# A change to a kernel

A Trainium2 kernel in Tile. Each change is traced through the code before it is run; then its result is given, and at the end why.

## The inputs

From the reference program:

~~~python
kernel_name = 'mk_seq_postln_d2_jaxref_r8_07a1cf'
~~~

The reference program's inputs, by name, type and shape:

~~~text
L0_attn_x: float32 [2, 1024, 128]
L0_attn_mask: bool [256, 256]
L0_attn_Wq: float32 [128, 128]
L0_attn_Wk: float32 [128, 128]
L0_attn_Wv: float32 [128, 128]
L0_attn_Wout: float32 [128, 128]
L0_ffn_wqkv: float32 [2, 128, 1536]
L0_ffn_q_scale: float32 [2, 64]
L0_ffn_k_scale: float32 [2, 64]
L0_ffn_wo: float32 [2, 512, 128]
L0_ffn_ln_g: float32 [2, 128]
L0_ffn_ln_b: float32 [2, 128]
L0_ffn_w1: float32 [2, 128, 682]
L0_ffn_b1: float32 [2, 682]
L0_ffn_w2: float32 [2, 341, 128]
L0_ffn_b2: float32 [2, 128]
L1_attn_Wq: float32 [2, 128, 128]
L1_attn_Wk: float32 [128, 128]
L1_attn_Wv: float32 [128, 128]
L1_attn_Wo: float32 [128, 256]
L1_ffn_gate_w: float32 [128, 8]
L1_ffn_fc_w: float32 [8, 128, 512]
L1_ffn_proj_w: float32 [8, 512, 128]
~~~

## The kernel

This version passes the check below. Parts that the changes do not touch are left out, as marked.

~~~python
from contextlib import ExitStack
import concourse.bass as bass
import concourse.tile as tile
from concourse import mybir
from concourse._compat import with_exitstack
F32 = mybir.dt.float32
AF = mybir.ActivationFunctionType
ALU = mybir.AluOpType
AX = mybir.AxisListType
P = 128
B = 2
T = 1024
D = 128
NBLK = 2
NT = 4
EPS = 1e-5
MASKED = -1.0e30
C_ID, C_SH, C_CARRY, C_BAND, C_BAND0, C_CAUSAL, C_REV, C_ONE, C_SEL = (
    0, 128, 256, 384, 512, 640, 768, 776, 777,
)
C_ALL = 777 + 8 * 128
@with_exitstack
def transformer_kernel(ctx: ExitStack, tc: tile.TileContext, a, out):
    nc = tc.nc
    blocks = [(b, hf) for hf in range(NBLK) for b in range(B)]
    cp = ctx.enter_context(tc.tile_pool(name="const", bufs=1))
    xp = ctx.enter_context(tc.tile_pool(name="x", bufs=3))
    sp = ctx.enter_context(tc.tile_pool(name="small", bufs=3))
    psum = {}
    def big(name):
        return psum["b"].tile([P, 1024], F32, tag="big", name=name)
    def acc_bank(name):
        return psum["1"].tile([P, 512], F32, tag="acc", name=name)
    def one_bank(name):
        return psum["1"].tile([P, 512], F32, tag="one", name=name)
    cst = cp.tile([P, C_ALL], F32, name="cst")
    nc.sync.dma_start(cst[:, :C_BAND], a["cst"][:, :C_BAND])
    x = {}
    for b, hf in blocks:
        x[b, hf] = xp.tile([P, NT, D], F32, tag=f"x{b}{hf}", name=f"x0_{b}{hf}")
    for hf in range(NBLK):
# ... lines 42 to 44 left out
    wa = cp.tile([P, 4, D], F32, name="wa")
    for n, w in enumerate(("Wq", "Wk", "Wv", "Wout")):
        nc.scalar.dma_start(wa[:, n, :], a[w])
    for hf in range(NBLK):
# ... lines 49 to 57 left out
    causal = cst[:, C_CAUSAL : C_CAUSAL + P]
    revidx = cst[:, C_REV : C_REV + 8]
    onerow = cst[:, C_ONE : C_ONE + 1]
    neghalf = cp.tile([P, 1], F32, name="neghalf")
    nc.vector.memset(neghalf, -0.5)
    def transpose_tiles(ps, src, n):
        for i in range(n):
            nc.tensor.transpose(ps[:, i * P : (i + 1) * P], src(i), ident)
    def norm_factors(y, n):
        st = sp.tile([P, n, 6], F32, tag="ln_st", name="ln_st")
        mv = sp.tile([P, n, 2], F32, tag="ln_mv", name="ln_mv")
        rs = sp.tile([P, n], F32, tag="ln_rs", name="ln_rs")
        for i in range(n):
            nc.vector.bn_stats(st[:, i, :], y[:, i, :])
        for i in range(n):
            nc.vector.bn_aggr(mv[:, i, :], st[:, i, :])
        nc.gpsimd.tensor_scalar_add(rs, mv[:, :, 1], EPS)
        nc.gpsimd.tensor_tensor(rs, rs, neghalf.to_broadcast([P, n]), ALU.pow)
        return mv, rs
    def norm_apply(o, y, factors, n):
        mv, rs = factors
        for i in range(n):
            nc.vector.tensor_scalar(
                o[:, i, :], y[:, i, :], mv[:, i, 0:1], rs[:, i : i + 1], ALU.subtract, ALU.mult
            )
    def layernorm(o, y, n):
        norm_apply(o, y, norm_factors(y, n), n)
    AHEAD = 7
    def first_attention(pool, pool2, psm):
        def ring(name):
            return psm.tile([P, 512], F32, tag="ring", bufs=7, name=name)
        def acc_tile(name):
            return psm.tile([P, 512], F32, tag="aa", bufs=1, name=name)
        UNITS, LATE = 16, 16 + AHEAD
        vps, kts = [], []
        for n in range(3):
            kt = pool.tile([P, T], F32, name=f"kTb{n}")
# ... lines 95 to 97 left out
        for n in range(4):
            qm = pool.tile([P, 512], F32, name=f"qm{n}")
            nc.vector.memset(qm, 0.0)
            qms.append(qm)
        for b in range(B):
            vp = pool.tile([P, 8, 16, 32], F32, name=f"vp{b}")
            nc.gpsimd.memset(vp, 1.0)
            vps.append(vp)
        xTs, zs, alls, qs = {}, {}, {}, {}
        def heads(tile):
            return tile.rearrange("(h r) t -> h r t", r=32)
        def prepare_x(b, hf):
            if hf == 0:
                xTs[b] = pool2.tile([P, T], F32, tag="xT", name=f"xT{b}", bufs=1)
                zs[b] = pool2.tile([P, 8, D], F32, tag="z", name=f"z{b}", bufs=1)
                alls[b] = [
                    pool.tile([P, T], F32, tag=f"all{n}", name=f"all{n}{b}") for n in range(2)
                ]
            ps = ring("ps_xT")
            transpose_tiles(ps, lambda i: x[b, hf][:, i, :], 4)
            part = xTs[b][:, hf * 512 : (hf + 1) * 512]
            (nc.vector.tensor_copy if hf else nc.scalar.copy)(part, ps)
        def project(b, hf, n):
            ps = ring("ps_qk")
            part = slice(hf * 512, (hf + 1) * 512)
            nc.tensor.matmul(ps, wa[:, n, :], xTs[b][:, part], start=True, stop=True)
            if n == 0:
                nc.scalar.activation(alls[b][n][:, part], ps, AF.Copy, scale=8.0 ** -0.5)
            else:
                nc.vector.tensor_copy(alls[b][n][:, part], ps)
        def spread(u):
# ... lines 129 to 137 left out
            for hf, q in enumerate((qa, qb)):
                qs[2 * u + hf] = pool2.tile([P, 512], F32, tag="q", name=f"q{u}{hf}", bufs=5)
                nc.gpsimd.tensor_copy(qs[2 * u + hf], q)
        def prepare_values(b, hf):
            ps = ring("ps_v")
            for i in range(4):
                t = hf * 4 + i
                nc.tensor.matmul(
                    ps[:, i * P : (i + 1) * P], xTs[b][:, t * P : (t + 1) * P], wa[:, 2, :],
                    start=True, stop=True,
                )
            nc.vector.tensor_copy(
                vps[b][:, hf * 4 : hf * 4 + 4, :, 0:8].rearrange("p t h d -> p (t h) d"),
                ps.rearrange("p (n d) -> p n d", d=8),
            )
        mxs, nms = {}, {}
        def max_score(m, h, j):
            q, k = qms[m % 4], kts[m // 2 % 3]
            if h == 0 and j == 0:
                mxs[m] = pool2.tile([P, 4, 4, 2], F32, tag="mx", name=f"mx{m}")
            qt, kh, head = h // 4, h // 2 % 2, 2 * (h % 2) + j
            s = ring("s_max")
            nc.tensor.matmul(
                s, q[32 * head : 32 * head + 32, qt * P : (qt + 1) * P],
                k[32 * head : 32 * head + 32, kh * 512 : (kh + 1) * 512],
                start=True, stop=True,
            )
            mx = mxs[m]
            return lambda: nc.vector.reduce_max(mx[:, head, qt, kh : kh + 1], s, axis=AX.X)
        def max_row(m):
            nm = pool2.tile([P, 16], F32, tag="nm", name=f"nm{m}")
            nc.vector.tensor_reduce(
                nm, mxs.pop(m).rearrange("p h t k -> p (h t) k"), AX.X, ALU.max, negate=True
            )
            nms[m] = nm
        def max_shift(m):
            ps = ring("ps_nm")
            nc.tensor.transpose(ps[:16, :P], nms.pop(m), ident)
            row = pool2.tile([16, P], F32, tag="row", name=f"row{m}")
            nc.vector.tensor_copy(row, ps[:16, :P])
            nc.sync.dma_start(
                heads(qs[m])[:, 8:9, :].rearrange("h r (t c) -> h r t c", c=P), row
            )
        prs, accs, avs = {}, {}, {}
        def exp_score(m, h, j):
            q, k = qs[m], kts[m // 2 % 3]
            kt, head = h // 2, 2 * (1 - h % 2) + j
            if h % 2 == 0 and j == 0:
                prs[m, kt] = pool2.tile([P, 4, 512], F32, tag="pr", name="pr", bufs=5)
            s = ring("s_exp")
            nc.tensor.matmul(
                s, k[32 * head : 32 * head + 32, kt * P : (kt + 1) * P],
                q[32 * head : 32 * head + 32, :], start=True, stop=True,
            )
            pr = prs[m, kt]
            return lambda: nc.scalar.activation(pr[:, head, :], s, AF.Exp)
        def values(m, kt):
            b, g = divmod(m // 2, 4)
            if kt == 0:
                accs[m] = acc_tile("av")
            pr = prs.pop((m, kt))
            for h in range(4):
                nc.tensor.matmul(
                    accs[m][32 * h : 32 * h + 32, :], vps[b][:, kt, 4 * g + h, :], pr[:, h, :],
                    start=(kt == 0), stop=(kt == 7),
                )
            if kt == 7:
                avs[m] = pool2.tile([P, 512], F32, tag="av", name="av")
                nc.scalar.copy(avs[m], accs.pop(m))
        def divide(m):
# ... lines 208 to 213 left out
            rd = sp.tile([P, 4, 4], F32, tag="rd", name="rd")
# ... lines 215 to 223 left out
        def finish_z(b, hf):
            if hf == 0:
                zTs[b] = pool2.tile([P, T], F32, tag="xT", name=f"zT{b}", bufs=1)
            ps = ring("ps_zT")
            transpose_tiles(ps, lambda i: zs[b][:, hf * 4 + i, :], 4)
            part = zTs[b][:, hf * 512 : (hf + 1) * 512]
            (nc.vector.tensor_copy if hf else nc.scalar.copy)(part, ps)
        def finish_out(b, hf):
# ... lines 232 to 238 left out
            y = xp.tile([P, NT, D], F32, tag="y", bufs=2, name=f"y{b}{hf}")
# ... lines 240 to 243 left out
            xn = xp.tile([P, NT, D], F32, tag=f"x{b}{hf}", name=f"x1_{b}{hf}")
            layernorm(xn, y, NT)
            x[b, hf] = xn
        also = {}
        def at(step, f, *args):
            also.setdefault(step, []).append((f, args))
        prepares = [(prepare_x, 0), (prepare_x, 1)]
# ... lines 251 to 255 left out
        for hf in range(2):
# ... lines 257 to 268 left out
        for hf in range(2):
            prepare_values(0, hf)
        stream = []
        for t in range(LATE + 16 * UNITS):
            m, h = divmod(t, 16)
            me, he = divmod(t - LATE, 16)
            pair_m = [(t, max_score, m, h, j) for j in range(2)] if m < UNITS else []
            pair_e = [(t, exp_score, me, he, j) for j in range(2)] if 0 <= me < UNITS else []
            stream += pair_m + pair_e if h % 2 == 0 else pair_e + pair_m
        LAG = 2
        due = [(LATE + 16 * m + 2 * kt + 1 + LAG, m, kt) for m in range(UNITS) for kt in range(8)]
        i = 0
        while i < len(stream) or due or also:
            t = stream[i][0] if i < len(stream) else 10 ** 6
            for group in (4, 3):
                part = stream[i : i + group]
                i += len(part)
                for consume in [f(*args) for _, f, *args in part]:
                    consume()
            t = stream[i][0] if i < len(stream) else 10 ** 6
            n_done = 0
            while due and due[0][0] <= t and (n_done == 0 or i >= len(stream)):
                _, m, kt = due.pop(0)
                values(m, kt)
                n_done += 1
                if i >= len(stream) and kt == 7:
                    break
            last = due[0][0] if due else 10 ** 6
            for step in sorted(also):
                if step <= min(t, last):
                    for f, args in also.pop(step):
                        f(*args)
    HID = 341
    CH = [(0, 128), (128, 128), (256, 85)]
    def load_local(pool, layer):
# ... lines 304 to 307 left out
        ):
            w[name] = pool.tile(shape, F32, tag=f"{name}{layer}", name=f"{name}_{layer}")
# ... lines 310 to 328 left out
    def local_layers(pool, pool2, psl, ws, tab):
        def double(name):
            return psl.tile([P, 1024], F32, tag="d", bufs=3, name=name)
        def single(name):
            return psl.tile([P, 512], F32, tag="s", bufs=2, name=name)
        x_in = dict(x)
        tabls = []
        for layer in range(2):
            tabl = tab if layer else pool.tile([P, 8, 2, 2, 64], F32, name="tabl0")
# ... lines 338 to 344 left out
        for n in range(5):
            v = pool.tile([P, 8, 65], F32, name=f"vb{n}")
            nc.gpsimd.memset(v[:, :, 64:65], 1.0)
            vbufs.append(v)
        for n in range(5):
            vhbufs.append(pool.tile([P, 8, 65], F32, name=f"vh{n}"))
        N = 32
        tiles = [(layer, b, t) for layer in range(2) for t in range(8) for b in range(B)]
        hTs, x1s, lasts, st = {}, {}, {}, [{} for _ in range(N)]
        def head(layer, b, hf):
            xb = x[b, hf]
            hT = pool2.tile([P, 513], F32, tag="hT", name="hT", bufs=4)
            ps = single("ps_hT")
            transpose_tiles(ps, lambda i: xb[:, i, :], NT)
            nc.scalar.copy(hT[0:64, 0:512], ps[0:64, :])
            nc.vector.tensor_copy(hT[64:128, 1:513], ps[64:128, :])
            if hf == 0:
                nc.gpsimd.memset(hT[64:128, 0:1], 0.0)
            else:
                nc.gpsimd.tensor_copy(hT[64:128, 0:1], hTs[layer, b, 0][64:128, 512:513])
            hTs[layer, b, hf] = hT
            x1s[layer, b, hf] = xp.tile([P, NT, D], F32, tag=f"x{b}{hf}", name=f"xl_{b}{hf}")
        ffs = {}
        def ff_shift(layer, b, hf):
# ... lines 369 to 376 left out
            else:
                lasts[layer, b] = pool2.tile([P, 64], F32, tag="last", name="last", bufs=4)
                nc.gpsimd.tensor_copy(lasts[layer, b], x1[:, 3, 64:128])
            h = pool2.tile([P, NT, D], F32, tag="h", name="h")
# ... lines 381 to 383 left out
        def ff_norm(layer, b, hf):
            f, w = ffs[layer, b, hf], ws[layer]
            norm_apply(f["h"], f["h"], f["ln"], NT)
            ps = single("ps_hn")
            transpose_tiles(ps, lambda i: f["h"][:, i, :], NT)
            hnT = pool2.tile([P, 512], F32, tag="hnT", name="hnT")
            nc.scalar.activation(hnT, ps, AF.Identity, scale=w["lng"], bias=w["lnb"])
            xb2 = pool2.tile([P, NT, D], F32, tag="xb2", name="xb2", bufs=2)
            nc.gpsimd.tensor_add(xb2, x1s[layer, b, hf], w["b2"].unsqueeze(1).to_broadcast([P, NT, D]))
            f["hnT"], f["xb2"], f["mts"] = hnT, xb2, []
        def ff_in(layer, b, hf, c):
# ... lines 395 to 402 left out
            gl = pool2.tile([P, 512], F32, tag="gl", name="gl", bufs=1)
            nc.scalar.activation(gl[:m], ps[:m, 512:], AF.Gelu, bias=w["b1"][:m, 1, c : c + 1])
            mt = pool2.tile([P, 512], F32, tag=f"mt{c}", name=f"mt{c}", bufs=1)
# ... lines 406 to 409 left out
        def ff_out(layer, b, hf):
            f, w = ffs.pop((layer, b, hf)), ws[layer]
            ps = single("ps_w2")
            for i in range(NT):
                for c, (c0, m) in enumerate(CH):
                    nc.tensor.matmul(
                        ps[:, i * P : (i + 1) * P], f["mts"][c][:m, i * P : (i + 1) * P],
                        w["w2"][:m, c, :], start=(c == 0), stop=(c == 2),
                    )
            x2 = xp.tile([P, NT, D], F32, tag=f"x{b}{hf}", name=f"xf_{b}{hf}")
            nc.vector.tensor_add(x2, ps.rearrange("p (t d) -> p t d", d=D), f["xb2"])
            x[b, hf] = x2
        def last_norm(b, hf):
            y = xp.tile([P, NT, D], F32, tag="y", bufs=2, name=f"yl{b}{hf}")
            nc.gpsimd.tensor_add(y, x[b, hf], x_in[b, hf])
            xn = xp.tile([P, NT, D], F32, tag=f"x{b}{hf}", name=f"x2_{b}{hf}")
            layernorm(xn, y, NT)
            x[b, hf] = xn
        def project(n):
            layer, b, t = tiles[n]
            s, w = st[n], ws[layer]
            s["hT"] = hTs[layer, b, t // NT][:, t % NT * P : (t % NT + 1) * P]
            ps = double("ps_qk2")
            for k in (1, 0):
                nc.tensor.matmul(
                    ps[:, k * 512 : (k + 1) * 512], s["hT"], w["wqkv"][:, k * 512 : (k + 1) * 512],
                    start=True, stop=True,
                )
            s["raw"] = pool2.tile([P, 1024], F32, tag="raw", name="raw", bufs=2)
            s["t1"] = pool2.tile([P, 2, 8, 64], F32, tag="t1", name="t1", bufs=3)
            for k in (1, 0):
                nc.scalar.copy(s["raw"][:, k * 512 : (k + 1) * 512], ps[:, k * 512 : (k + 1) * 512])
            for k in (1, 0):
                nc.vector.tensor_mul(
                    s["t1"][:, k], ps[:, k * 512 : (k + 1) * 512].rearrange("p (h d) -> p h d", d=64),
                    tabls[layer][:, t, 0, k, :].unsqueeze(1).to_broadcast([P, 8, 64]),
                )
            s["sq"] = pool2.tile([P, 1024], F32, tag="sq", name="sq", bufs=1)
            nc.scalar.activation(s["sq"], s["raw"], AF.Square)
            s["t2"] = pool2.tile([P, 2, 8, 64], F32, tag="t2", name="t2", bufs=2)
            raw4 = s["raw"].rearrange("p (n h d) -> p n h d", n=2, d=64)
            for lo, hi in ((0, 32), (32, 0)):
                nc.gpsimd.tensor_mul(
                    s["t2"][:, :, :, lo : lo + 32],
                    raw4[:, :, :, hi : hi + 32],
                    tabls[layer][:, t, 1, :, lo : lo + 32].unsqueeze(2).to_broadcast([P, 2, 8, 32]),
                )
        def project_v(n):
            layer, b, t = tiles[n]
            s = st[n]
            ps = single("ps_v2")
            nc.tensor.matmul(ps, s["hT"], ws[layer]["wqkv"][:, 1024:1536], start=True, stop=True)
            s["v"], s["vh"] = vbufs[n % 5], vhbufs[n % 5]
            s["v_ps"] = ps
        def keep_v(n):
            layer, b, t = tiles[n]
            s = st[n]
            nc.scalar.copy(s["v"][:, :, 0:64], s.pop("v_ps").rearrange("p (h d) -> p h d", d=64))
            if t:
                nc.sync.dma_start(s["vh"][0:64], st[n - 2]["v"][64:128])
            else:
                nc.gpsimd.memset(s["vh"][0:64], 0.0)
            nc.sync.dma_start(s["vh"][64:128], s["v"][0:64])
        def rotate(n):
            s = st[n]
            rn = s["rn"] = pool2.tile([P, 16], F32, tag="rn", name="rn", bufs=4)
            nc.vector.reduce_sum(rn, s.pop("sq").rearrange("p (h d) -> p h d", d=64), axis=AX.X)
            nc.gpsimd.tensor_scalar_max(rn, rn, 1e-24)
            nc.gpsimd.tensor_tensor(rn, rn, neghalf.to_broadcast([P, 16]), ALU.pow)
        def rotate_sum(n):
            s = st[n]
            rot = s["rot"] = s["t1"].rearrange("p n h d -> p (n h d)")
            nc.vector.tensor_add(rot, rot, s.pop("t2").rearrange("p n h d -> p (n h d)"))
        def scale_k(n):
            s = st[n]
            k = s["t1"][:, 1]
            nc.gpsimd.tensor_mul(k, k, s["rn"][:, 8:16].unsqueeze(2).to_broadcast([P, 8, 64]))
        def transpose_qk(n):
            layer, b, t = tiles[n]
            s = st[n]
            ps = double("ps_rot")
            transpose_tiles(ps, lambda j: s["rot"][:, j * P : (j + 1) * P], 8)
            s["qT"] = pool2.tile([P, 4, P], F32, tag="qT2", name="qT2", bufs=1)
            kT = s["kT"] = pool2.tile([P, 4, 192], F32, tag="kT2", name="kT2", bufs=4)
            nc.scalar.copy(kT[:, :, 64:192], ps[:, 512:].rearrange("p (c k) -> p c k", c=4))
            nc.scalar.copy(s["qT"].rearrange("p c q -> p (c q)"), ps[:, :512])
            if t:
                nc.gpsimd.tensor_copy(kT[:, :, 0:64], st[n - 2]["kT"][:, :, 128:192])
            else:
                nc.gpsimd.memset(kT[:, :, 0:64], 0.0)
        def scores(n):
            layer, b, t = tiles[n]
            s = st[n]
            ps = double("ps_sim")
            psv = ps.rearrange("p (r c k) -> p r c k", r=2, k=P)
            for c in range(4):
                for win in range(2):
                    for r in range(2):
                        nc.tensor.matmul(
                            psv[64 * win : 64 * win + 64, r, c, :],
                            s["qT"][64 * r : 64 * r + 64, c, 64 * win : 64 * win + 64],
                            s["kT"][64 * r : 64 * r + 64, c, 64 * win : 64 * win + P],
                            start=True, stop=True,
                        )
            pm = s["pm"] = pool2.tile([P, 8, P], F32, tag="pm", name="pm", bufs=2)
            for r in range(2):
                nc.vector.tensor_add(
                    pm[:, 4 * r : 4 * r + 4, :], psv[:, r],
                    (band0 if t == 0 else band).unsqueeze(1).to_broadcast([P, 4, P]),
                )
            nb = s["nb"] = pool2.tile([P, 8], F32, tag="nb", name="nb", bufs=2)
            nc.vector.tensor_reduce(nb, pm, AX.X, ALU.max)
            nb3 = nb.rearrange("p (r c) -> p r c", r=2)
            nc.vector.scalar_tensor_tensor(
                nb3, nb3, -1.0, s["rn"][:, 0:8].rearrange("p (c r) -> p r c", r=2), ALU.mult, ALU.mult
            )
        def exps(n):
            s = st[n]
            for k in range(8):
                head = 2 * (k % 4) + k // 4
                nc.scalar.activation(
                    s["pm"][:, k, :], s["pm"][:, k, :], AF.Exp,
                    scale=s["rn"][:, head : head + 1], bias=s["nb"][:, k : k + 1],
                )
        def transpose_p(n):
            s = st[n]
            ps = double("ps_pT")
            transpose_tiles(ps, lambda k: s["pm"][:, k, :], 8)
            pT = s["pT"] = pool2.tile([P, 8, P], F32, tag="pT", name="pT", bufs=1)
            nc.scalar.copy(pT.rearrange("p n q -> p (n q)"), ps)
        def outputs(n):
            s = st[n]
            ps = s["po"] = double("ps_o")
            for r in range(2):
                for c in range(4):
                    for win in range(2):
                        nc.tensor.matmul(
                            ps[64 * win : 64 * win + 64, r * 512 + c * 65 : r * 512 + (c + 1) * 65],
                            s["pT"][:, 4 * r + c, 64 * win : 64 * win + 64],
                            s["v" if win else "vh"][:, 2 * c + r, :],
                            start=True, stop=True,
                        )
        def divide(n):
            s = st[n]
            po = s.pop("po").rearrange("p (r x) -> p r x", r=2)[:, :, :260].rearrange(
                "p r (c d) -> p r c d", d=65
            )
            rs = sp.tile([P, 2, 4], F32, tag="rs", name="rs", bufs=4)
            nc.vector.reciprocal(rs, po[:, :, :, 64])
            o = s["o"] = pool2.tile([P, 4, 2, 64], F32, tag="o", name="o", bufs=2)
            nc.vector.tensor_mul(
                o.rearrange("p c r d -> p r c d"), po[:, :, :, 0:64],
                rs.unsqueeze(3).to_broadcast([P, 2, 4, 64]),
            )
        def transpose_o(n):
            s = st[n]
            ps = single("ps_oT")
            transpose_tiles(ps, lambda c: s["o"][:, c].rearrange("p r d -> p (r d)"), 4)
            oT = s["oT"] = pool2.tile([P, 4, P], F32, tag="oT", name="oT", bufs=1)
            nc.scalar.copy(oT.rearrange("p c q -> p (c q)"), ps)
        def add_out(n):
            layer, b, t = tiles[n]
            s = st[n]
            ps = single("ps_wo")
            for c in range(4):
                nc.tensor.matmul(
                    ps[:, :D], s["oT"][:, c, :], ws[layer]["wo"][:, c, :], start=(c == 0), stop=(c == 3)
                )
            s["wo_ps"] = ps
        def add_x(n):
            layer, b, t = tiles[n]
            nc.vector.tensor_add(
                x1s[layer, b, t // NT][:, t % NT, :], st[n].pop("wo_ps")[:, :D],
                x[b, t // NT][:, t % NT, :],
            )
        more = {}
        def at(step, f, *args):
            more.setdefault(step, []).append((f, args))
        for layer in range(2):
# ... lines 589 to 600 left out
        for hf in range(NBLK):
            for b in range(B):
                head(0, b, hf)
        def run(f, n):
            if 0 <= n < N:
                f(n)
        for step in range(N + 9):
            run(scale_k, step - 1)
            run(transpose_qk, step - 2)
            run(transpose_p, step - 3)
            run(project, step)
            run(scores, step - 2)
            run(transpose_o, step - 4)
            run(outputs, step - 3)
            run(exps, step - 2)
            run(rotate, step)
            run(project_v, step)
            run(divide, step - 3)
            run(add_out, step - 4)
            run(rotate_sum, step)
            run(add_x, step - 4)
            run(keep_v, step)
            for f, args in more.pop(step, ()):
                f(*args)
        assert not more
    def second_attention(pool, pool2, wc, woc, cs):
        kTs = {b: pool.tile([P, T], F32, name=f"kTc{b}") for b in range(B)}
        vs = {b: pool.tile([P, 8, D], F32, name=f"vc{b}") for b in range(B)}
        for b, hf in blocks:
            xb = x[b, hf]
            ps = one_bank("ps_xTc")
            transpose_tiles(ps, lambda i: xb[:, i, :], NT)
            xT = pool2.tile([P, 512], F32, tag="xTc", name="xTc")
            nc.scalar.copy(xT, ps)
            y = xp.tile([P, NT, D], F32, tag="y", bufs=2, name=f"yc{b}{hf}")
            for i in range(NT):
                t = hf * NT + i
                ps = big("ps_qkv")
                nc.tensor.matmul(
                    ps[:, :512], xT[:, i * P : (i + 1) * P], wc, start=True, stop=True
                )
                nc.scalar.copy(vs[b][:, t, :], ps[:, 384:512])
                q4 = ps[:, :384].rearrange("p (n s d) -> p n s d", n=3, s=2)
                t1 = pool2.tile([P, 3, 2, 64], F32, tag="t1c", name="t1c")
                t2 = pool2.tile([P, 3, 2, 64], F32, tag="t2c", name="t2c")
                nc.vector.tensor_mul(
                    t1.rearrange("p n s d -> p (n s) d"),
                    q4.rearrange("p n s d -> p (n s) d"),
                    cs[:, t, 0, :].unsqueeze(1).to_broadcast([P, 6, 64]),
                )
                nc.vector.tensor_mul(
                    t2.rearrange("p n s d -> p (n s) d"),
                    q4.rearrange("p n s d -> p (n s) d"),
                    cs[:, t, 1, :].unsqueeze(1).to_broadcast([P, 6, 64]),
                )
                rot = pool2.tile([P, 3, 2, 64], F32, tag="rotc", name="rotc")
                nc.gpsimd.tensor_sub(rot[:, :, 0, :], t1[:, :, 0, :], t2[:, :, 1, :])
                nc.gpsimd.tensor_add(rot[:, :, 1, :], t1[:, :, 1, :], t2[:, :, 0, :])
                ps = one_bank("ps_rotc")
                transpose_tiles(ps, lambda n: rot[:, n].rearrange("p s d -> p (s d)"), 3)
                qT = pool2.tile([P, 2, P], F32, tag="qTc", name="qTc")
                nc.scalar.activation(
                    qT.rearrange("p n q -> p (n q)"), ps[:, :256], AF.Copy, scale=float(D) ** -0.5
                )
                nc.vector.tensor_copy(kTs[b][:, t * P : (t + 1) * P], ps[:, 256:384])
                n_k = (t + 1) * P
                pc = pool2.tile([P, 2, T], F32, tag="pc", name="pc")
                sums = sp.tile([P, 2], F32, tag="sumc", name="sumc")
                nmx = sp.tile([P, 2], F32, tag="nmxc", name="nmxc")
                for n in range(2):
                    ps = big("ps_sc")
                    for k0 in range(0, n_k, 512):
                        k1 = min(k0 + 512, n_k)
                        nc.tensor.matmul(
                            ps[:, k0:k1], qT[:, n, :], kTs[b][:, k0:k1], start=True, stop=True
                        )
                    nc.vector.tensor_add(ps[:, n_k - P : n_k], ps[:, n_k - P : n_k], causal)
                    nc.vector.tensor_reduce(
                        nmx[:, n : n + 1], ps[:, :n_k], AX.X, ALU.max, negate=True
                    )
                    nc.scalar.activation(
                        pc[:, n, :n_k], ps[:, :n_k], AF.Exp,
                        bias=nmx[:, n : n + 1], accum_out=sums[:, n : n + 1],
                    )
                nc.vector.reciprocal(sums, sums)
                pT = pool2.tile([P, 8, 2, P], F32, tag="pTc", name="pTc")
                for k0 in range(0, t + 1, 4):
                    k1 = min(k0 + 4, t + 1)
                    ps = big("ps_pTc")
                    transpose_tiles(
                        ps,
                        lambda j: pc[:, j % 2, (k0 + j // 2) * P : (k0 + j // 2 + 1) * P],
                        2 * (k1 - k0),
                    )
                    copy = nc.scalar.copy if k0 else nc.vector.tensor_copy
                    copy(
                        pT[:, k0:k1].rearrange("p k n q -> p (k n q)"), ps[:, : 256 * (k1 - k0)]
                    )
                ot = acc_bank("ps_oc")
                for kt in range(t + 1):
                    nc.tensor.matmul(
                        ot[:, :256], vs[b][:, kt, :], pT[:, kt].rearrange("p n q -> p (n q)"),
                        start=(kt == 0), stop=(kt == t),
                    )
                oT = pool2.tile([P, 2, P], F32, tag="oTc", name="oTc")
                nc.scalar.copy(oT.rearrange("p n q -> p (n q)"), ot[:, :256])
                ps = one_bank("ps_woc")
                for n in range(2):
                    nc.tensor.matmul(
                        ps[:, n * P : (n + 1) * P], oT[:, n, :], woc[:, n, :],
                        start=True, stop=True,
                    )
                nc.vector.scalar_tensor_tensor(
                    y[:, i, :], ps[:, :P], sums[:, 0:1], xb[:, i, :], ALU.mult, ALU.add
                )
                nc.vector.scalar_tensor_tensor(
                    y[:, i, :], ps[:, P:256], sums[:, 1:2], y[:, i, :], ALU.mult, ALU.add
                )
            xn = xp.tile([P, NT, D], F32, tag=f"x{b}{hf}", name=f"x3_{b}{hf}")
            layernorm(xn, y, NT)
            x[b, hf] = xn
    def experts(pool2, gate, fc, proj):
        for b, hf in blocks:
            xb = x[b, hf]
            ps = one_bank("ps_xTm")
            transpose_tiles(ps, lambda i: xb[:, i, :], NT)
            xT = pool2.tile([P, 512], F32, tag="xTm", name="xTm")
            nc.scalar.copy(xT, ps)
            ps = one_bank("ps_gate")
            for i in range(NT):
                nc.tensor.matmul(
                    ps[:, i * 8 : (i + 1) * 8], xT[:, i * P : (i + 1) * P], gate,
                    start=True, stop=True,
                )
            lg = ps[:, : NT * 8].rearrange("p (t e) -> p t e", e=8)
            rev = revidx.unsqueeze(1).to_broadcast([P, NT, 8])
            def wide(v):
                return v.unsqueeze(2).to_broadcast([P, NT, 8])
            def tile8(tag):
                return sp.tile([P, NT, 8], F32, tag=tag, name=tag)
            def tile1(tag):
                return sp.tile([P, NT], F32, tag=tag, name=tag)
# ... lines 743 to 747 left out
            def best(n):
                m = tile1(f"g_m{n}")
                nc.vector.reduce_max(m, ex, axis=AX.X)
                oh = tile8(f"g_oh{n}")
                nc.vector.tensor_tensor(oh, ex, wide(m), ALU.is_equal)
                nc.vector.tensor_mul(oh, oh, rev)
                at = tile1(f"g_at{n}")
                nc.vector.reduce_max(at, oh, axis=AX.X)
                nc.vector.tensor_tensor(oh, oh, wide(at), ALU.is_equal)
                won = tile8(f"g_won{n}")
                nc.vector.tensor_mul(won, oh, ex)
                return m, won
# ... lines 760 to 769 left out
            wT = pool2.tile([8, 512], F32, tag="wT", name="wT")
            nc.scalar.copy(wT, ps[:8, :])
            oT = acc_bank("ps_moe")
            for e in range(8):
# ... lines 774 to 777 left out
                we = pool2.tile([P, 512], F32, tag="we", name="we")
                nc.vector.tensor_copy(we, psw)
                for f2 in range(2):
# ... lines 781 to 787 left out
                    g = pool2.tile([P, 2, 512], F32, tag="gm", name="gm", bufs=3)
# ... lines 789 to 795 left out
            oS = pool2.tile([P, 512], F32, tag="oS", name="oS")
# ... lines 797 to 799 left out
            y = xp.tile([P, NT, D], F32, tag="y", bufs=2, name=f"ym{b}{hf}")
            nc.vector.tensor_add(y, ps.rearrange("p (t d) -> p t d", d=D), xb)
            xn = xp.tile([P, NT, D], F32, tag=f"x{b}{hf}", name=f"x4_{b}{hf}")
            layernorm(xn, y, NT)
            x[b, hf] = xn
    def store():
        for b, hf in blocks:
            nc.sync.dma_start(
                out[b, hf * 512 : (hf + 1) * 512].rearrange("(t p) d -> p t d", p=P), x[b, hf]
            )
    wl = ctx.enter_context(tc.tile_pool(name="wl", bufs=1))
    ws = [load_local(wl, 0)]
    tab = wl.tile([P, 8, 2, 2, 64], F32, name="tab")
    nc.sync.dma_start(tab, a["tab"].rearrange("(t p) a b d -> p t a b d", p=P))
    wc = wl.tile([P, 512], F32, name="wc")
    nc.sync.dma_start(wc, a["wc"])
    cs = wl.tile([P, 8, 2, 64], F32, name="cs")
    nc.sync.dma_start(cs, a["cs"].rearrange("(t p) s d -> p t s d", p=P))
    woc = wl.tile([P, 2, D], F32, name="woc")
    nc.sync.dma_start(woc, a["woc"].rearrange("(n p) d -> p n d", p=P))
    gate = wl.tile([P, 8], F32, name="gate")
    nc.sync.dma_start(gate, a["gate_w"])
    ws.append(load_local(wl, 1))
    ordered = {mybir.EngineType.PE, mybir.EngineType.Activation, mybir.EngineType.DVE}
    with (
        tc.tile_pool(name="a1", bufs=1) as p1, tc.tile_pool(name="a2", bufs=2) as p2,
        tc.tile_pool(name="psm", bufs=1, space=bass.MemoryType.PSUM) as psm,
        tc.manual_schedule(engines=ordered),
    ):
        first_attention(p1, p2, psm)
    with (
        tc.tile_pool(name="l1", bufs=1) as p1, tc.tile_pool(name="l2", bufs=1) as p2,
        tc.tile_pool(name="psl", bufs=1, space=bass.MemoryType.PSUM) as psl,
        tc.manual_schedule(engines=ordered | {mybir.EngineType.Pool}),
    ):
        local_layers(p1, p2, psl, ws, tab)
    psum["b"] = ctx.enter_context(tc.tile_pool(name="psb", bufs=3, space=bass.MemoryType.PSUM))
    psum["1"] = ctx.enter_context(tc.tile_pool(name="ps1", bufs=1, space=bass.MemoryType.PSUM))
    we = ctx.enter_context(tc.tile_pool(name="we", bufs=1))
    fc = we.tile([P, 8, 512], F32, name="fc")
    proj = we.tile([P, 8, 4, D], F32, name="proj")
# ... lines 841 to 843 left out
    with tc.tile_pool(name="c1", bufs=1) as p1, tc.tile_pool(name="c2", bufs=2) as p2:
        second_attention(p1, p2, wc, woc, cs)
    with tc.tile_pool(name="m2", bufs=2) as p2:
        experts(p2, gate, fc, proj)
    store()
def _constants():
    import numpy as np
    f = np.float32
    cst = np.zeros((P, C_ALL), f)
# ... lines 853 to 871 left out
    scale = base[None] ** ((t - f(T // 2)) / f(32))[:, None]
# ... lines 873 to 880 left out
    cs = np.stack([np.cos(ang), np.sin(ang)], axis=1).astype(f)
    return {"cst": cst, "tab": tab, "cs": cs}
_PLAIN = {
# ... lines 884 to 889 left out
def kernel(**inputs):
# ... lines 891 to 904 left out
    for k, v in data.items():
        v = np.ascontiguousarray(v)
        arrays[f"in_{k}"] = v
        aps[k] = nc.dram_tensor(f"in_{k}", v.shape, mybir.dt.from_np(v.dtype), kind="ExternalInput").ap()
    out = nc.dram_tensor("out", (B, T, D), F32, kind="ExternalOutput").ap()
# ... lines 910 to 914 left out
~~~

## The check

Each version is built for the chip and then run in the instruction-level simulator with its race detector on. The run must end, and the outputs must be finite and agree with the reference within bounds. A version can fail by a data race, a semaphore race, a deadlock, NaN or inf, wrong values, a read of memory that it has not written, or a refusal by the build. The simulator fills memory that was never written with NaN and refuses most reads of bytes that still belong to an earlier tile. Tile gives a tile its slot at its first write; tiles of one tag take their slots in the order in which the code first writes them, while other ready work may be reordered; a deadlock over slots is found when the kernel is built.

## Change 1, to the kernel above

~~~diff
--- before.py
+++ after.py
@@ -155,7 +155,7 @@
             q, k = qms[m % 4], kts[m // 2 % 3]
             if h == 0 and j == 0:
                 mxs[m] = pool2.tile([P, 4, 4, 2], F32, tag="mx", name=f"mx{m}")
-            qt, kh, head = h // 4, h // 2 % 2, 2 * (h % 2) + j
+            qt, kh, head = h // 4, h // 2 % 2, h % 2 + 2 * j
             s = ring("s_max")
             nc.tensor.matmul(
                 s, q[32 * head : 32 * head + 32, qt * P : (qt + 1) * P],
@@ -181,7 +181,7 @@
         prs, accs, avs = {}, {}, {}
         def exp_score(m, h, j):
             q, k = qs[m], kts[m // 2 % 3]
-            kt, head = h // 2, 2 * (1 - h % 2) + j
+            kt, head = h // 2, 1 - h % 2 + 2 * j
             if h % 2 == 0 and j == 0:
                 prs[m, kt] = pool2.tile([P, 4, 512], F32, tag="pr", name="pr", bufs=5)
             s = ring("s_exp")
@@ -272,10 +272,11 @@
         for t in range(LATE + 16 * UNITS):
             m, h = divmod(t, 16)
             me, he = divmod(t - LATE, 16)
-            pair_m = [(t, max_score, m, h, j) for j in range(2)] if m < UNITS else []
-            pair_e = [(t, exp_score, me, he, j) for j in range(2)] if 0 <= me < UNITS else []
-            stream += pair_m + pair_e if h % 2 == 0 else pair_e + pair_m
-        LAG = 2
+            for j in range(2):
+                one_m = [(t, max_score, m, h, j)] if m < UNITS else []
+                one_e = [(t, exp_score, me, he, j)] if 0 <= me < UNITS else []
+                stream += one_m + one_e if h % 2 == 0 else one_e + one_m
+        LAG = 3
         due = [(LATE + 16 * m + 2 * kt + 1 + LAG, m, kt) for m in range(UNITS) for kt in range(8)]
         i = 0
         while i < len(stream) or due or also:
@@ -286,11 +287,9 @@
                 for consume in [f(*args) for _, f, *args in part]:
                     consume()
             t = stream[i][0] if i < len(stream) else 10 ** 6
-            n_done = 0
-            while due and due[0][0] <= t and (n_done == 0 or i >= len(stream)):
+            while due and due[0][0] <= t:
                 _, m, kt = due.pop(0)
                 values(m, kt)
-                n_done += 1
                 if i >= len(stream) and kt == 7:
                     break
             last = due[0][0] if due else 10 ** 6
@@ -623,102 +622,146 @@
             for f, args in more.pop(step, ()):
                 f(*args)
         assert not more
-    def second_attention(pool, pool2, wc, woc, cs):
+    def second_attention(pool, pool2, psc, wc, woc, cs):
+        def double(name):
+            return psc.tile([P, 1024], F32, tag="d", bufs=3, name=name)
+        def single(name):
+            return psc.tile([P, 512], F32, tag="s", bufs=2, name=name)
+        N = 16
+        tiles = [(b, t) for t in range(8) for b in range(B)]
         kTs = {b: pool.tile([P, T], F32, name=f"kTc{b}") for b in range(B)}
         vs = {b: pool.tile([P, 8, D], F32, name=f"vc{b}") for b in range(B)}
-        for b, hf in blocks:
-            xb = x[b, hf]
-            ps = one_bank("ps_xTc")
-            transpose_tiles(ps, lambda i: xb[:, i, :], NT)
-            xT = pool2.tile([P, 512], F32, tag="xTc", name="xTc")
-            nc.scalar.copy(xT, ps)
-            y = xp.tile([P, NT, D], F32, tag="y", bufs=2, name=f"yc{b}{hf}")
-            for i in range(NT):
-                t = hf * NT + i
-                ps = big("ps_qkv")
-                nc.tensor.matmul(
-                    ps[:, :512], xT[:, i * P : (i + 1) * P], wc, start=True, stop=True
-                )
-                nc.scalar.copy(vs[b][:, t, :], ps[:, 384:512])
-                q4 = ps[:, :384].rearrange("p (n s d) -> p n s d", n=3, s=2)
-                t1 = pool2.tile([P, 3, 2, 64], F32, tag="t1c", name="t1c")
-                t2 = pool2.tile([P, 3, 2, 64], F32, tag="t2c", name="t2c")
+        xTs, ys, st = {}, {}, [{} for _ in range(N)]
+        def head(b, hf):
+            ps = single("ps_xTc")
+            transpose_tiles(ps, lambda i: x[b, hf][:, i, :], NT)
+            xTs[b, hf] = pool2.tile([P, 512], F32, tag="xTc", name="xTc", bufs=4)
+            nc.scalar.copy(xTs[b, hf], ps)
+            ys[b, hf] = pool2.tile([P, NT, D], F32, tag="yc", name=f"yc{b}{hf}", bufs=4)
+        def project(n):
+            b, t = tiles[n]
+            s = st[n]
+            hf, i = divmod(t, NT)
+            ps = s["ps"] = single("ps_qkv")
+            nc.tensor.matmul(
+                ps, xTs[b, hf][:, i * P : (i + 1) * P], wc, start=True, stop=True
+            )
+        def rotate(n):
+            b, t = tiles[n]
+            s = st[n]
+            ps = s.pop("ps")
+            q4 = ps[:, :384].rearrange("p (n d) -> p n d", d=64)
+            t1 = pool2.tile([P, 3, 2, 64], F32, tag="t1c", name="t1c", bufs=2)
+            t2 = pool2.tile([P, 3, 2, 64], F32, tag="t2c", name="t2c", bufs=2)
+            for k, o in enumerate((t1, t2)):
                 nc.vector.tensor_mul(
-                    t1.rearrange("p n s d -> p (n s) d"),
-                    q4.rearrange("p n s d -> p (n s) d"),
-                    cs[:, t, 0, :].unsqueeze(1).to_broadcast([P, 6, 64]),
-                )
-                nc.vector.tensor_mul(
-                    t2.rearrange("p n s d -> p (n s) d"),
-                    q4.rearrange("p n s d -> p (n s) d"),
-                    cs[:, t, 1, :].unsqueeze(1).to_broadcast([P, 6, 64]),
-                )
-                rot = pool2.tile([P, 3, 2, 64], F32, tag="rotc", name="rotc")
-                nc.gpsimd.tensor_sub(rot[:, :, 0, :], t1[:, :, 0, :], t2[:, :, 1, :])
-                nc.gpsimd.tensor_add(rot[:, :, 1, :], t1[:, :, 1, :], t2[:, :, 0, :])
-                ps = one_bank("ps_rotc")
-                transpose_tiles(ps, lambda n: rot[:, n].rearrange("p s d -> p (s d)"), 3)
-                qT = pool2.tile([P, 2, P], F32, tag="qTc", name="qTc")
+                    o.rearrange("p n s d -> p (n s) d"), q4,
+                    cs[:, t, k, :].unsqueeze(1).to_broadcast([P, 6, 64]),
+                )
+            nc.scalar.copy(vs[b][:, t, :], ps[:, 384:512])
+            rot = s["rot"] = pool2.tile([P, 3, 2, 64], F32, tag="rotc", name="rotc", bufs=2)
+            nc.gpsimd.tensor_sub(rot[:, :, 0, :], t1[:, :, 0, :], t2[:, :, 1, :])
+            nc.gpsimd.tensor_add(rot[:, :, 1, :], t1[:, :, 1, :], t2[:, :, 0, :])
+        def transpose_qk(n):
+            b, t = tiles[n]
+            s = st[n]
+            ps = single("ps_rotc")
+            transpose_tiles(ps, lambda k: s["rot"][:, k].rearrange("p s d -> p (s d)"), 3)
+            s["qT"] = pool2.tile([P, 2, P], F32, tag="qTc", name="qTc", bufs=2)
+            nc.scalar.activation(
+                s["qT"].rearrange("p n q -> p (n q)"), ps[:, :256], AF.Copy, scale=float(D) ** -0.5
+            )
+            nc.vector.tensor_copy(kTs[b][:, t * P : (t + 1) * P], ps[:, 256:384])
+        def scores(n):
+            b, t = tiles[n]
+            s = st[n]
+            n_k = (t + 1) * P
+            s["pc"] = pool2.tile([P, 2, T], F32, tag="pc", name="pc", bufs=2)
+            s["sums"] = pool2.tile([P, 2], F32, tag="sumc", name="sumc", bufs=4)
+            nmx = pool2.tile([P, 2], F32, tag="nmxc", name="nmxc", bufs=2)
+            for k in range(2):
+                ps = double("ps_sc")
+                for k0 in range(0, n_k, 512):
+                    k1 = min(k0 + 512, n_k)
+                    nc.tensor.matmul(
+                        ps[:, k0:k1], s["qT"][:, k, :], kTs[b][:, k0:k1], start=True, stop=True
+                    )
+                nc.vector.tensor_add(ps[:, n_k - P : n_k], ps[:, n_k - P : n_k], causal)
+                nc.vector.tensor_reduce(nmx[:, k : k + 1], ps[:, :n_k], AX.X, ALU.max, negate=True)
                 nc.scalar.activation(
-                    qT.rearrange("p n q -> p (n q)"), ps[:, :256], AF.Copy, scale=float(D) ** -0.5
-                )
-                nc.vector.tensor_copy(kTs[b][:, t * P : (t + 1) * P], ps[:, 256:384])
-                n_k = (t + 1) * P
-                pc = pool2.tile([P, 2, T], F32, tag="pc", name="pc")
-                sums = sp.tile([P, 2], F32, tag="sumc", name="sumc")
-                nmx = sp.tile([P, 2], F32, tag="nmxc", name="nmxc")
-                for n in range(2):
-                    ps = big("ps_sc")
-                    for k0 in range(0, n_k, 512):
-                        k1 = min(k0 + 512, n_k)
-                        nc.tensor.matmul(
-                            ps[:, k0:k1], qT[:, n, :], kTs[b][:, k0:k1], start=True, stop=True
-                        )
-                    nc.vector.tensor_add(ps[:, n_k - P : n_k], ps[:, n_k - P : n_k], causal)
-                    nc.vector.tensor_reduce(
-                        nmx[:, n : n + 1], ps[:, :n_k], AX.X, ALU.max, negate=True
-                    )
-                    nc.scalar.activation(
-                        pc[:, n, :n_k], ps[:, :n_k], AF.Exp,
-                        bias=nmx[:, n : n + 1], accum_out=sums[:, n : n + 1],
-                    )
-                nc.vector.reciprocal(sums, sums)
-                pT = pool2.tile([P, 8, 2, P], F32, tag="pTc", name="pTc")
-                for k0 in range(0, t + 1, 4):
-                    k1 = min(k0 + 4, t + 1)
-                    ps = big("ps_pTc")
-                    transpose_tiles(
-                        ps,
-                        lambda j: pc[:, j % 2, (k0 + j // 2) * P : (k0 + j // 2 + 1) * P],
-                        2 * (k1 - k0),
-                    )
-                    copy = nc.scalar.copy if k0 else nc.vector.tensor_copy
-                    copy(
-                        pT[:, k0:k1].rearrange("p k n q -> p (k n q)"), ps[:, : 256 * (k1 - k0)]
-                    )
-                ot = acc_bank("ps_oc")
-                for kt in range(t + 1):
-                    nc.tensor.matmul(
-                        ot[:, :256], vs[b][:, kt, :], pT[:, kt].rearrange("p n q -> p (n q)"),
-                        start=(kt == 0), stop=(kt == t),
-                    )
-                oT = pool2.tile([P, 2, P], F32, tag="oTc", name="oTc")
-                nc.scalar.copy(oT.rearrange("p n q -> p (n q)"), ot[:, :256])
-                ps = one_bank("ps_woc")
-                for n in range(2):
-                    nc.tensor.matmul(
-                        ps[:, n * P : (n + 1) * P], oT[:, n, :], woc[:, n, :],
-                        start=True, stop=True,
-                    )
-                nc.vector.scalar_tensor_tensor(
-                    y[:, i, :], ps[:, :P], sums[:, 0:1], xb[:, i, :], ALU.mult, ALU.add
-                )
-                nc.vector.scalar_tensor_tensor(
-                    y[:, i, :], ps[:, P:256], sums[:, 1:2], y[:, i, :], ALU.mult, ALU.add
-                )
+                    s["pc"][:, k, :n_k], ps[:, :n_k], AF.Exp,
+                    bias=nmx[:, k : k + 1], accum_out=s["sums"][:, k : k + 1],
+                )
+        def transpose_p(n):
+            b, t = tiles[n]
+            s = st[n]
+            nc.vector.reciprocal(s["sums"], s["sums"])
+            s["pT"] = pool2.tile([P, 8, 2, P], F32, tag="pTc", name="pTc", bufs=2)
+            for k0 in range(0, t + 1, 4):
+                k1 = min(k0 + 4, t + 1)
+                ps = double("ps_pTc")
+                transpose_tiles(
+                    ps,
+                    lambda j: s["pc"][:, j % 2, (k0 + j // 2) * P : (k0 + j // 2 + 1) * P],
+                    2 * (k1 - k0),
+                )
+                copy = nc.scalar.copy if k0 == 0 else nc.vector.tensor_copy
+                copy(s["pT"][:, k0:k1].rearrange("p k n q -> p (k n q)"), ps[:, : 256 * (k1 - k0)])
+        def outputs(n):
+            b, t = tiles[n]
+            s = st[n]
+            ot = single("ps_oc")
+            for kt in range(t + 1):
+                nc.tensor.matmul(
+                    ot[:, :256], vs[b][:, kt, :], s["pT"][:, kt].rearrange("p n q -> p (n q)"),
+                    start=(kt == 0), stop=(kt == t),
+                )
+            s["oT"] = pool2.tile([P, 2, P], F32, tag="oTc", name="oTc", bufs=2)
+            nc.scalar.copy(s["oT"].rearrange("p n q -> p (n q)"), ot[:, :256])
+        def add_out(n):
+            b, t = tiles[n]
+            s = st[n]
+            hf, i = divmod(t, NT)
+            ps = single("ps_woc")
+            for k in range(2):
+                nc.tensor.matmul(
+                    ps[:, k * P : (k + 1) * P], s["oT"][:, k, :], woc[:, k, :], start=True, stop=True
+                )
+            y = ys[b, hf][:, i, :]
+            nc.vector.scalar_tensor_tensor(
+                y, ps[:, :P], s["sums"][:, 0:1], x[b, hf][:, i, :], ALU.mult, ALU.add
+            )
+            nc.vector.scalar_tensor_tensor(
+                y, ps[:, P:256], s["sums"][:, 1:2], y, ALU.mult, ALU.add
+            )
+        lns = {}
+        def norm(b, hf):
+            lns[b, hf] = norm_factors(ys[b, hf], NT)
+        def norm_end(b, hf):
             xn = xp.tile([P, NT, D], F32, tag=f"x{b}{hf}", name=f"x3_{b}{hf}")
-            layernorm(xn, y, NT)
+            norm_apply(xn, ys[b, hf], lns[b, hf], NT)
             x[b, hf] = xn
+        def run(f, n):
+            if 0 <= n < N:
+                f(n)
+        for hf in range(NBLK):
+            for b in range(B):
+                head(b, hf)
+        for step in range(N + 3):
+            run(transpose_qk, step - 1)
+            run(transpose_p, step - 2)
+            run(project, step)
+            run(scores, step - 1)
+            run(outputs, step - 2)
+            run(rotate, step)
+            run(add_out, step - 3)
+            for hf in range(NBLK):
+                for b in range(B):
+                    last = 8 * hf + 6 + b
+                    if step == last + 3:
+                        norm(b, hf)
+                    if step == last + 4 or (step == last + 3 and step == N + 2):
+                        norm_end(b, hf)
     def experts(pool2, gate, fc, proj):
         for b, hf in blocks:
             xb = x[b, hf]
@@ -833,16 +876,20 @@
         tc.manual_schedule(engines=ordered | {mybir.EngineType.Pool}),
     ):
         local_layers(p1, p2, psl, ws, tab)
-    psum["b"] = ctx.enter_context(tc.tile_pool(name="psb", bufs=3, space=bass.MemoryType.PSUM))
-    psum["1"] = ctx.enter_context(tc.tile_pool(name="ps1", bufs=1, space=bass.MemoryType.PSUM))
     we = ctx.enter_context(tc.tile_pool(name="we", bufs=1))
     fc = we.tile([P, 8, 512], F32, name="fc")
     proj = we.tile([P, 8, 4, D], F32, name="proj")
     for e in range(8):
         nc.sync.dma_start(fc[:, e, :], a["fc_w"][e])
         nc.sync.dma_start(proj[:, e], a["proj_w"][e].rearrange("(c p) d -> p c d", p=P))
-    with tc.tile_pool(name="c1", bufs=1) as p1, tc.tile_pool(name="c2", bufs=2) as p2:
-        second_attention(p1, p2, wc, woc, cs)
+    with (
+        tc.tile_pool(name="c1", bufs=1) as p1, tc.tile_pool(name="c2", bufs=1) as p2,
+        tc.tile_pool(name="psc", bufs=1, space=bass.MemoryType.PSUM) as psc,
+        tc.manual_schedule(engines=ordered | {mybir.EngineType.Pool}),
+    ):
+        second_attention(p1, p2, psc, wc, woc, cs)
+    psum["b"] = ctx.enter_context(tc.tile_pool(name="psb", bufs=3, space=bass.MemoryType.PSUM))
+    psum["1"] = ctx.enter_context(tc.tile_pool(name="ps1", bufs=1, space=bass.MemoryType.PSUM))
     with tc.tile_pool(name="m2", bufs=2) as p2:
         experts(p2, gate, fc, proj)
     store()
~~~

### Trace

1. The hunks in the diff's order.
 - `max_score`: head becomes `h % 2 + 2 * j`. It touches `qms`, `kts`, `mxs[m]` and ring banks.
 - `exp_score`: head becomes `1 - h % 2 + 2 * j`. It touches `pr` and ring banks.
 - Stream: m and e items now alternate singly, and `LAG` goes from 2 to 3.
 - Drain of `due`: the limit of one `values` call per round is removed.
 - `second_attention`: rewritten as a 19-step software pipeline, with PSUM tags `d` (3) and `s` (2), new tag counts, and `yc` in place of `y`.
 - Driver: pool `psc` under a manual schedule with four ordered engines. `psb` and `ps1` are opened later.

2. Coverage of heads. In `max_score`, even h gives heads 0 and 2, and odd h gives 1 and 3. With `h // 4` and `h // 2 % 2`, h=0..15 covers 4 qt × 2 kh × 4 heads = 32 cells, each once, so `max_row` reads a full `mx`. In `exp_score`, even h gives 1 and 3, and odd h gives 0 and 2. `pr` is created at even h, j=0, and one kt covers h=2kt and 2kt+1, which is all four heads. The destination `pr[:, head, :]` and the operand rows use the same head.

3. Stream order. LATE is 23, so h even means he odd. At t=24: m head 0, e head 0, m head 2, e head 2. At t=23: e head 1, m head 1, e head 3, m head 3. Can `mxs[m]` be read before creation? At h=0 the j=0 entry still comes first. The number of items per t is unchanged (2 or 4), so the 4/3 groups end at the same t values as before.

4. Ring slots: seven one-bank `ring` tiles plus one `aa` tile make 8 banks. Each group issues at most 4 matmuls into 4 tiles, then consumes them all. Every tile seven back has its reader earlier in program order. Neighbouring matmuls in different row tiles write different `ring` tiles, hence different banks, so no row-tile collision in a bank arises between them.

5. `LAG = 3`: does `pr` (bufs=5) run out? For kt=0 of unit 0, scores fall at t=23 and 24, and `values` is due at 23+1+3 = 27. A round moves 7 items, 1.75 steps of t. By the end of the round that passes 27, tiles kt=1 (t=25) and kt=2 (t=27) may exist, and that round can reach at most t=28. kt=3 begins at 29. So at most 3 tiles are live, or 4 with slack, below 5. `values` reads `prs` only after both score steps, since t ≥ 27 exceeds 24.

6. Multiple `values` per round: `accs[m]` has one bank. `values(m, 7)` emits `nc.scalar.copy(avs[m], accs.pop(m))` before `values(m+1, 0)` creates the next, so PE waits only for an earlier ACT instruction. At the end of the stream t is 10**6 and the loop drains until kt==7. The `also` functions then follow, bounded by `last`. It ends with `due` and `also` empty.

7. Does a late `values(m, 7)` fall behind `divide(m)`? It is now due at LATE+16m+18, against +17 before. The registrations of `divide` are in left-out lines, so their step numbers are unknown. Only a step of exactly +17 or so would be hurt; nothing printed shows one. This stays open as a residual risk.

8. PSUM for `second_attention`: `d` is 3 × 4096 B = 6 banks, `s` is 2 banks, total 8. `psl` is closed before, and `psb`/`ps1` (6 + 2) open after `psc` closes. Before `experts`, no printed use of `big`, `acc_bank` or `one_bank` remains.

9. SBUF growth: `xTc` +4096 B and `yc` +8192 B, with small `sumc`/`nmxc`. The other counts equal the old pool count of 2. c2 is about 61 KiB and c1 16 KiB. x and y are 28 KiB, `we` 32 KiB, `cst` and `wa` 9 KiB, and the known `wl` tiles 15 KiB. These sum to about 161 KiB. `load_local` is partly left out; its visible uses (`wqkv`, `wo`, `w2`, w1) suggest about 12 KiB per layer. That gives about 186 KiB against roughly 208 KiB, no close call.

10. First trips. `head` fills four `xTc` tiles through `s`, each copied at once.
 - Step 0: `project(0)`, `rotate(0)` write `vs[0][:, 0]` and `rot`.
 - Step 1: `transpose_qk(0)` writes `qT` and `kTs[0][:, 0:128]`, `project(1)`, then `scores(0)` reads just those 128 columns, then `rotate(1)`.
 - Step 2: `transpose_qk(1)`, `transpose_p(0)`, `project(2)`, `scores(1)`, `outputs(0)` reading `vs[0][:, 0]`, written at step 0.
 - Step 3: `add_out(0)` reads `oT` and `sums` after the reciprocal.

11. Can the `s` ring deadlock? Per step: rotc (read at once), qkv (held), oc (read at once), then `rotate` reads qkv, then woc. At oc the second slot was rotc's, already copied by ACT and DVE. At woc either slot is free, as qkv's readers are emitted. Next rotc and qkv likewise find readers earlier. `d` tiles are consumed before the next creation. Program order is thus a valid completion order for all four ordered engines.

12. SBUF lifetimes at middle step s=9. `oT(7)` is created in `outputs(7)` while `oT(6)` awaits `add_out(6)`: 2 live, bufs 2, and `oT(5)` was read at step 8. `sums` of 8, 7 and 6 are live: 3 of 4. `pc(7)` is transposed before `scores(8)` writes `pc(8)`. `rot(8)` is read by `transpose_qk(8)` before `rotate(9)`.

13. n=15 (b=1, t=7): n_k=1024, two matmuls of 512 in separate banks. `transpose_p` makes two `d` tiles of 8 transposes, 1024 columns each. `copy` covers `256 * 4` columns, all written. For t=4 the second piece has 2 transposes and copies 256 columns. `pT[:, kt]` is read only for kt ≤ t.

14. Norms: `last = 8 * hf + 6 + b` is n of t = 4hf+3. `add_out(6)` runs at step 9, before `norm(0, 0)` in the same step. Ends are at 10, 11, 18 and, for b=1, hf=1, at 18 through the `step == N + 2` clause, after its own `norm`. range(19) includes 18. All four `x[b, hf]` are replaced, and only after their last residual read. `ys` has 4 tiles for 4 blocks.

15. Operands: `rotate` reads PSUM with one SBUF operand on DVE. Pool gets only `t1`, `t2`, `rot` and norm tiles, all SBUF, as the Trainium skill's PSUM page demands (GpSimd cannot access PSUM). The DVE multiplies and the ACT copy read the same qkv bank; simultaneous reads would collide by that page, but Tile serialises two engines on one bank within a tensor. `[P, 6, 64]` matches `q4` from 384 columns.

16. Arithmetic: scale on q, causal on the last 128 columns, `accum_out` per k, residual plus both heads. These equal the old formulae; the swapped copy engine moves the same bytes.

17. Weighing: no printed line gives a failure. The riskiest new access is the `s` bank held from `project` to `rotate` across `outputs`. It is closed by `ps = s.pop("ps")` being read before `add_out` takes a third tile. The left-out `divide` step against `LAG = 3` is the remaining doubt. The forecast is that the version passes.

Verdict before the run: it passes the check (chance of passing: 86 in 100).

### Result

The version passed the check.

## Why change 1 passed

A near version deadlocked:

~~~text
DeadlockException: Deadlock detected!
Tile pr_4375 (needed by I-4382, InstActivation from kernel.py::193) is waiting for a slot of tag 'pr' (without tag= or offset=, a tile's tag is its name) of pool 'a2' (bufs=5); all of that tag's slots are held by pr_4297, pr_4313, pr_4326, pr_4342, pr_4362.
Tile s_exp_4404 (needed by I-4405, InstMatmult from kernel.py::188) is waiting for a slot of tag 'ring' of pool 'psm' (bufs=7); all of that tag's slots are held by s_exp_4376, s_exp_4378, s_exp_4380, s_exp_4391, s_exp_4394, s_exp_4396, s_exp_4398.
If the tiles on a line above must be live at the same time, raise bufs= for their tag or give some of them another tag.
[cut]
~~~

From that version to this one:

~~~diff
--- before.py
+++ after.py
@@ -288,9 +288,7 @@
                     consume()
             t = stream[i][0] if i < len(stream) else 10 ** 6
-            n_done = 0
-            while due and due[0][0] <= t and (n_done == 0 or i >= len(stream)):
+            while due and due[0][0] <= t:
                 _, m, kt = due.pop(0)
                 values(m, kt)
-                n_done += 1
                 if i >= len(stream) and kt == 7:
                     break
~~~

The tail of the `first_attention` stream is where it could most easily have broken. From t=256 only exp items remain, two per t, so a round of 7 items spans 3.5 steps of t while a `pr` tile falls due every 2. `while due and due[0][0] <= t:` drains all due tiles. At most 4 tail tiles are then live against `bufs=5`.

The near version kept `n_done == 0` with the same `LAG = 3`. One call per round falls behind from i=980. The printed ids fit this schedule exactly: `pr_4375` is unit 15, kt 5 (item 1012), and the five holders are kt 0 to 4. ACT stops at I-4382, waiting for `values(15, 0)`. PE still runs `values(14, 7)` and the next four scores. It then needs an eighth `ring` bank for `s_exp_4404`, while seven wait for ACT. `values(15, 0)` stands after that matmul, so the wait closes a cycle.

With the limit gone, `values(15, 0)` is already issued at the t=267 check, before item 1012. The first kernel kept the limit but had `LAG = 2`, one call ahead: `values(15, 0)` came at the t=274 check, directly after item 1012's group. The rule, slots freed only by later instructions, comes from the message and the code's order.

On a chip. No chip run of this version is shown, and a pass in the simulator leaves that open.

The trace in hindsight. The forecast was right. Steps 5 and 6 come nearest: step 5 counts `pr` tiles against 5, and step 6 sees the per-round limit go. Step 5's "7 items, 1.75 steps of t" is false for the tail, where it is 3.5; its bound of 4 live tiles still holds there. Step 6 never asks what the removed limit would do with `LAG = 3`. Step 17's "riskiest new access is the `s` bank" is false: the `pr` and `ring` cycle was the narrow place. Step 7 rested on left-out registrations of `divide`; the pass settles that doubt for the simulator. Step 9's `load_local` size was an estimate, and the build accepted the space.

To carry over. When a software-pipelined stream changes its lag or its per-round drain limit, compare production and drain rates in the tail too, where one of two interleaved streams has ended. Count both the tile slots and the PSUM ring tiles that the in-order engine needs before the freeing call.
